# A change to a kernel

A Trainium2 kernel in raw Bass. Each change is traced through the code before it is run; then its result is given, and at the end why.

## The inputs

From the reference program:

~~~python
kernel_name = 'mk_flamingo_gated_d2_seqx_r8_6d2371'
~~~

The reference program's inputs, by name, type and shape:

~~~text
x: float32 [128, 64, 128]
ctx_1024: float32 [128, 64, 128]
g_xattn: float32 [2]
g_ffn: float32 [2]
L0_xattn_ln1_g: float32 [128]
L0_xattn_ln1_b: float32 [128]
L0_xattn_ln2_g: float32 [128]
L0_xattn_ln2_b: float32 [128]
L0_xattn_Wq: float32 [128, 1024]
L0_xattn_Wkv: float32 [128, 2048]
L0_xattn_Wo: float32 [1024, 128]
L0_ffn_Wg: float32 [128, 8]
L0_ffn_bg: float32 [8]
L0_ffn_W1: float32 [8, 128, 512]
L0_ffn_b1: float32 [8, 512]
L0_ffn_W2: float32 [8, 512, 128]
L0_ffn_b2: float32 [8, 128]
L1_xattn_wq: float32 [128, 128]
L1_xattn_bq: float32 [128]
L1_xattn_wk: float32 [128, 128]
L1_xattn_bk: float32 [128]
L1_xattn_wv: float32 [128, 128]
L1_xattn_bv: float32 [128]
L1_xattn_wo: float32 [128, 128]
L1_xattn_bo: float32 [128]
L1_ffn_wg: float32 [8, 128]
L1_ffn_w1: float32 [8, 256, 128]
L1_ffn_w3: float32 [8, 256, 128]
L1_ffn_w2: float32 [8, 128, 256]
~~~

## The kernel

This version passes the check below. Parts that the changes do not touch are left out, as marked.

~~~python
from contextlib import ExitStack
import concourse.bass as bass
from concourse import mybir
from concourse.alu_op_type import AluOpType as ALU
F32 = mybir.dt.float32
F32R = mybir.dt.float32r
ACT = mybir.ActivationFunctionType
AX = mybir.AxisListType
P = 128
B, S, D = 128, 64, 128
TOK = B * S
NT = TOK // P
# ... lines 13 to 20 left out
E0, F0 = 8, 512
H1, DH1 = 16, 8
E1, I1 = 8, 256
MT = 512
NM = TOK // MT
def exists(g, n):
    return (0 <= g < n) if isinstance(g, int) else True
# ... lines 28 to 30 left out
def layer_norm_factors(nc, vec, stats, mean, rstd, tmp, step_done, sqrt_ready):
# ... lines 32 to 40 left out
    step(nc.vector.tensor_scalar(mean, mean, 0.5, None, ALU.mult))
    step(nc.vector.tensor_tensor(arg, m_even, m_odd, ALU.subtract))
    step(nc.vector.tensor_tensor(arg, arg, arg, ALU.mult))
    step(nc.vector.tensor_tensor(var, v_even, v_odd, ALU.add))
    step(nc.vector.tensor_scalar(var, var, 1.0 / P, None, ALU.mult))
    step(nc.vector.scalar_tensor_tensor(var, arg, 0.25, var, ALU.mult, ALU.add))
# ... lines 47 to 49 left out
def factors_again(nc, vec, rstd, tmp, step_done, sqrt_ready):
# ... lines 51 to 57 left out
    step(nc.vector.tensor_tensor(arg, rstd, rstd, ALU.mult))
    step(nc.vector.tensor_tensor(arg, arg, var, ALU.mult))
# ... lines 60 to 62 left out
    step(nc.vector.tensor_tensor(rstd, rstd, var, ALU.mult))
def build(nc, x, ctx_in, g_xattn, g_ffn, ln1_g, ln1_b, ln2_g, ln2_b, wq0, wkv0, wo0,
          gate0, gate0_b, w1_0, b1_0, w2_0, b2_0, wq1, bq1, wk1, bk1, wv1, bv1, wo1, bo1,
          gate1, w1_1, w3_1, w2_1, out):
    with ExitStack() as stack:
        def sem(name):
            return stack.enter_context(nc.semaphore(name))
        def sb(name, shape, dt=F32):
            return stack.enter_context(nc.sbuf_tensor(name, shape, dt))
# ... lines 72 to 82 left out
        with ExitStack() as inner:
            experts_0(nc, inner, sem, gate0, gate0_b, w1_0, b1_0, w2_0, b2_0,
# ... lines 85 to 91 left out
def attention_0(nc, stack, new_sem, x, ctx_in, g_xattn, g_ffn, ln1_g, ln1_b, ln2_g, ln2_b, wq0, wkv0, wo0,
                x_sb, ctx_sb, ident, gates, stats, mean, rstd, tmp, cols):
    def sb(name, shape, dt=F32):
        return stack.enter_context(nc.sbuf_tensor(name, shape, dt))
    def sem(name):
        return new_sem("a0_" + name)
# ... lines 98 to 101 left out
    with ExitStack() as setup:
        def ssb(name, shape, dt=F32):
            return setup.enter_context(nc.sbuf_tensor(name, shape, dt))
# ... lines 105 to 113 left out
        pT = [setup.enter_context(nc.psum_tensor(f"s_pT{i}", [DH0, 4, P], F32)) for i in range(6)]
        pA = setup.enter_context(nc.psum_tensor("s_pA", [P, 4, P], F32))
        pB = setup.enter_context(nc.psum_tensor("s_pB", [P, 4, P], F32))
# ... lines 117 to 126 left out
        block = setup.enter_context(nc.Block())
# ... lines 128 to 130 left out
        def _(sp):
            for i, v in enumerate((g_xattn, g_ffn)):
                sp.dma_start(g_row[:, 2 * i:2 * i + 2],
                             v.rearrange("(a n) -> a n", a=1).broadcast_to([P, 2])).then_inc(gates_in, 16)
            def rows(i):
                sp.dma_start(x_sb[:, i * LT:(i + 1) * LT, :], xv[:, i * LT:(i + 1) * LT, :]).then_inc(rows_in[i], 16)
            rows(0)
            rows(1)
# ... lines 139 to 141 left out
            for i in range(2, NL):
                rows(i)
        @block.gpsimd
        def _(pool):
            for i, v in enumerate((ln1_g, ln1_b, ln2_g, ln2_b)):
# ... lines 147 to 151 left out
            for c in range(4):
                hs = slice(4 * c, 4 * c + 4)
                pool.wait_ge(score_hi_ready, c + 1)
                nc.gpsimd.tensor_tensor(score_lo[:, hs, :], scaled[:], score_hi[:, hs, :].bitcast(F32),
                                        ALU.subtract).then_inc(score_lo_ready, 1)
                pool.wait_ge(valued_ready, 2 * c + 2)
                nc.gpsimd.tensor_tensor(value_lo[:, hs, :], valued[:], value_hi[:, hs, :].bitcast(F32),
                                        ALU.subtract).then_inc(value_lo_ready, 1)
        @block.scalar
        def _(act):
# ... lines 162 to 165 left out
            def take_turned(c):
                for i in range(3):
# ... lines 168 to 170 left out
                    nc.scalar.copy(wT[c % 2][:, i, :, :], pT[3 * (c % 2) + i][:]).then_inc(wT_taken, 1)
# ... lines 172 to 213 left out
        def _(vec):
# ... lines 215 to 222 left out
            for c in range(4):
# ... lines 224 to 227 left out
                nc.vector.tensor_scalar(scaled[:], pA[:], SCALE0, None, ALU.mult).then_inc(scaled_ready, 1)
# ... lines 229 to 254 left out
    def ps(name, shape):
        return stack.enter_context(nc.psum_tensor("a0_" + name, shape, F32))
# ... lines 257 to 278 left out
    block = stack.enter_context(nc.Block())
# ... lines 280 to 294 left out
    def _(pe):
        def split_product(o, w_hi, w_lo, m_hi, m_lo, start=True, stop=True):
            nc.tensor.matmul(o, w_hi, m_hi, start=start, stop=False)
            nc.tensor.matmul(o, w_hi, m_lo, start=False, stop=False)
            return nc.tensor.matmul(o, w_lo, m_hi, start=False, stop=stop)
        def query_chunk(g, j, c):
# ... lines 301 to 305 left out
            for h in range(2):
                last = split_product(p_queries[:, h, :, :], score_hi[:, 2 * c + h, :], score_lo[:, 2 * c + h, :],
                                     latT_hi[j][:], latT_lo[j][:])
            last.then_inc(queries_made, 1)
        def project(g, r):
# ... lines 311 to 314 left out
            for h in (2 * r, 2 * r + 1):
                last = split_product(p_proj[:], value_hi[:, h, :], value_lo[:, h, :], attended_hi[:, h, :, :],
# ... lines 317 to 319 left out
        def steps(g, j):
            for u in range(UN):
# ... lines 322 to 344 left out
                if exists(ga, NG):
# ... lines 346 to 350 left out
                    split_product(p_attended[:], rows_hi[ja][:, ua % GB, :], rows_lo[ja][:, ua % GB, :],
# ... lines 352 to 364 left out
                if u == 5 and exists(g - 2, NG):
                    if exists(g + 1, NG):
                        pe.wait_ge(rows_lo_ready, g + 2)
                    elif exists(g - 3, NG):
# ... lines 369 to 378 left out
    def _(act):
        def take_projection(g):
# ... lines 381 to 383 left out
            nc.scalar.copy(projT[:], p_proj[:]).then_inc(proj_ready, 1)
        def take_queries(g, c):
# ... lines 386 to 388 left out
            nc.scalar.copy(queries[:, c, :, :, :].rearrange("p b h s -> p h b s"),
                           p_queries[:]).then_inc(queries_ready, 1)
        def steps(g, j):
            for u in range(UN):
# ... lines 393 to 398 left out
                if exists(gt, NG):
# ... lines 400 to 402 left out
                    nc.scalar.copy(probsT_hi[u % 2][:], p_probsT[u % 2][:]).then_inc(probsT_hi_ready, 1)
                ga, ua = unit_before(g, u, 3)
                if exists(ga, NG):
# ... lines 406 to 409 left out
                    nc.scalar.copy(attended_hi[:, UN * half:UN * half + UN, b, :],
# ... lines 411 to 419 left out
                if u == 2 and exists(g + 1, NG):
# ... lines 421 to 423 left out
                    nc.scalar.copy(rows_hi[1 - j][:], p_turn[:]).then_inc(rows_hi_ready, 1)
        over_groups(act, steps)
    @block.vector
    def _(vec):
        def steps(g, j):
            for u in range(UN):
                gs, us = unit_before(g, u, 1)
                if exists(gs, NG):
                    k = UN * gs + us
                    vec.wait_ge(exps_ready, k + 1)
                    if exists(gs - 1, NG) or us >= 2:
# ... lines 435 to 441 left out
                if exists(gt, NG):
                    vec.wait_ge(probsT_hi_ready, UN * gt + ut + 1)
                    nc.vector.tensor_tensor(probsT_lo[u % 2][:], p_probsT[u % 2][:], probsT_hi[u % 2][:].bitcast(F32),
                                            ALU.subtract).then_inc(probsT_lo_ready, 1)
                ga, ua = unit_before(g, u, 3)
                if exists(ga, NG):
# ... lines 448 to 450 left out
                    nc.vector.tensor_tensor(attended_lo[:, own, b, :], p_attended[:], attended_hi[:, own, b, :].bitcast(F32),
                                            ALU.subtract).then_inc(attended_lo_ready, 1)
                if u == 1 and exists(g + 1, NG):
# ... lines 454 to 457 left out
                    for kind in range(2):
                        src = p_turn[:, 2 * kind:2 * kind + 2, :].rearrange("p t (two s) -> p (t two) s", two=2)
                        nc.vector.tensor_scalar(kvT[1 - j][:, :, kind, :], src, cols[:, 2 * kind:2 * kind + 1],
                                                cols[:, 2 * kind + 1:2 * kind + 2], ALU.mult, ALU.add).then_inc(kvT_ready, 1)
# ... lines 462 to 465 left out
                if u == 3 and exists(g + 1, NG):
                    vec.wait_ge(rows_hi_ready, g + 2)
                    nc.vector.tensor_tensor(rows_lo[1 - j][:], p_turn[:], rows_hi[1 - j][:].bitcast(F32),
                                            ALU.subtract).then_inc(rows_lo_ready, 1)
# ... lines 470 to 473 left out
                if u == 4 and exists(g + 2, NG):
                    if exists(g + 1, NG):
                        vec.wait_ge(rows_turned, g + 2)
                    for kind, (rows, behind) in enumerate(((ctx_sb, NT), (x_sb, 0))):
                        for t in range(2):
                            tile = 2 * (g + 2) + t
                            factor = bass.ds(tile + behind, 1)
                            last = nc.vector.tensor_scalar(normed[:, 2 * kind + t, :], rows[:, bass.ds(tile, 1), :],
                                                           mean[:, factor], rstd[:, factor],
                                                           ALU.subtract, ALU.mult)
# ... lines 484 to 493 left out
    def _(pool):
        def steps(g, j):
            for u in range(UN):
                gs, us = unit_before(g, u, 1)
                if exists(gs, NG):
                    k = UN * gs + us
                    pool.wait_ge(rsums_ready, k + 1)
                    if exists(gs - 1, NG) or us >= 2:
                        pool.wait_ge(probs_turned, k - 1)
                    nc.gpsimd.tensor_tensor(probs[us % 2][:], exps[us % 2][:],
                                            rsums[us % 2][:].unsqueeze(2).broadcast_to([P, 4, P]),
                                            ALU.mult).then_inc(probs_ready, 1)
                if u == 1 and exists(g + 1, NG):
                    pool.wait_ge(lat_hi_ready, g + 2)
                    nc.gpsimd.tensor_tensor(latT_lo[1 - j][:], kvT[1 - j][:, :, 1, :], latT_hi[1 - j][:].bitcast(F32),
                                            ALU.subtract).then_inc(lat_lo_ready, 1)
        over_groups(pool, steps)
def new_factors(nc, new_sem, tag, stats, mean, rstd, tmp):
    step_done = new_sem(tag + "_ln_step")
    sqrt_ready = new_sem(tag + "_sqrt_ready")
    def on_vector(vec):
        layer_norm_factors(nc, vec, stats, mean, rstd, tmp, step_done, sqrt_ready)
    def on_scalar(act):
        act.wait_ge(step_done, ROOT_AT)
        nc.scalar.activation(tmp[:, 2, :], tmp[:, 0, :], ACT.Sqrt).then_inc(sqrt_ready, 1)
    return on_vector, on_scalar
def expert_weights_0(nc, stack, new_sem, gate0, gate0_b, w1_0, b1_0, w2_0, b2_0, stats, mean, rstd, tmp):
    def sb(name, shape, dt=F32):
# ... lines 522 to 539 stand in the diff
            for n, (i, s) in enumerate(parts):
                dst = views[i][0][:].rearrange("p (e c) m -> p e c m", e=E0)
                for e in range(s * half, (s + 1) * half):
                    sp.dma_start(dst[:, e, :, :], views[i][1][:, e, :, :]).then_inc(weights_in[n], 16)
        @block.gpsimd
        def _(pool):
            pool.dma_start(router[:], gate0).then_inc(small_in, 16)
            pool.dma_start(router_b[:], gate0_b.rearrange("(a n) -> a n", a=1).broadcast_to([P, E0])).then_inc(small_in, 16)
            for e in range(E0):
                pool.dma_start(up_b[:, e, :], b1_0[e, :].rearrange("(c p) -> p c", p=P),
                               allow_slow_non_contiguous=True).then_inc(small_in, 16)
            pool.dma_start(down_b[:], b2_0.rearrange("e f -> f e"), allow_slow_non_contiguous=True).then_inc(small_in, 16)
            pool.wait_ge(small_in, 16 * (E0 + 3))
        @block.scalar
        def _(act):
            factors_scalar(act)
# ... lines 556 to 577 stand in the diff
        raw_router = setup.enter_context(nc.sbuf_tensor("m1_raw_router", [E1, P], F32))
        banks = [setup.enter_context(nc.psum_tensor(f"m1_bank{i}", [P, 4, P], F32)) for i in range(4)]
        weights_in = [new_sem(f"m1_in{i}") for i in range(3)]
        turned = new_sem("m1_turned")
        hi_ready = new_sem("m1_weights_hi")
        lo_ready = new_sem("m1_weights_lo")
        router_turned = new_sem("m1_router_turned")
# ... lines 585 to 591 stand in the diff
                sp.dma_start(raw[i][:].rearrange("p (e c) h -> p e c h", e=E1),
                             w.rearrange("e (c p) h -> p e c h", p=P)).then_inc(weights_in[i], 16)
            sp.dma_start(raw[2][:].rearrange("p (e c) i -> p e (c i)", e=E1),
                         w2_1.rearrange("e h i -> h e i")).then_inc(weights_in[2], 16)
            sp.dma_start(raw_router[:], gate1).then_inc(weights_in[2], 16)
        @block.tensor
        def _(pe):
            for i in range(3):
# ... lines 600 to 611 stand in the diff
            factors_scalar(act)
            for n in range(3 * quads):
                i, q = divmod(n, quads)
                act.wait_ge(turned, n + 1)
                nc.scalar.copy(hi_lo[i][0][:, 4 * q:4 * q + 4, :], banks[n % 4][:]).then_inc(hi_ready, 1)
        @block.vector
        def _(vec):
            factors_vector(vec)
# ... lines 620 to 635 stand in the diff
    ROWS_TURN, LOGITS, SPLIT = (1, 3, 5) if gated else (2, 5, 6)
    GATE_A, GATE_B, GATE_C = (4, 6, 8) if gated else (7, 10, 13)
    GATES_TURN, OUT_TURN, NORM = (11, 14, 15) if gated else (18, 23, 28)
    TT = MT // P
    def sb(name, shape, dt=F32):
        return stack.enter_context(nc.sbuf_tensor(f"{tag}_{name}", shape, dt))
    def sem(name):
        return new_sem(f"{tag}_{name}")
    def ps(name, shape):
        return stack.enter_context(nc.psum_tensor(f"{tag}_{name}", shape, F32))
    normed = sb("normed", [P, TT, D])
    xT = sb("xT", [P, MT])
    xT_hi = [sb(f"xT_hi{j}", [P, MT], F32R) for j in range(2)]
# ... lines 649 to 658 stand in the diff
    acc = [sb(f"acc{j}", [P, MT]) for j in range(2)]
    small = {name: sb(name, [P, TT, n_exp]) for name in ("logits", "shifted", "exps", "soft", "rank", "mask", "weights")}
# ... lines 661 to 667 stand in the diff
    p_out = [ps(f"p_out{i}", [P, MT]) for i in range(2)]
    p_turn = ps("p_turn", [P, MT])
    const_step = sem("const_step")
    normed_ready, rows_turned, xT_ready = sem("normed_ready"), sem("rows_turned"), sem("xT_ready")
    xT_hi_ready, split_ready = sem("xT_hi_ready"), sem("split_ready")
    logits_made, gate_step, exps_ready = sem("logits_made"), sem("gate_step"), sem("exps_ready")
    weights_turned, gatesT_ready = sem("weights_turned"), sem("gatesT_ready")
# ... lines 675 to 683 stand in the diff
    stats_written = sem("stats_written") if out is None else None
# ... lines 685 to 694 stand in the diff
        for g in (-2, -1, 0, 1):
            steps(g, g % 2)
        with engine.Fori(1, NM // 2 - 1) as it:
            for j in range(2):
                steps(2 * it + j, j)
        for g in (NM - 2, NM - 1, NM):
            steps(g, g % 2)
    def gates_wanted(g, e):
        return 16 * (n_exp // GATE_RING * g + e // GATE_RING + 1)
    @block.sync
    def _(sp):
        def steps(g, j):
            if exists(g, NM):
                sp.wait_ge(gatesT_ready, g + 1)
                if exists(g - 2, NM):
                    for i in range(GATE_RING):
                        sp.wait_ge(gate_rows_in[i], gates_wanted(g - 2, n_exp - GATE_RING + i))
                sp.dma_start(gates_dram[j], gatesT[:]).then_inc(gates_stored, 16)
                sp.wait_ge(gates_stored, 16 * (g + 1))
                for e in range(n_exp):
                    if exists(g - 1, NM) or e >= GATE_RING:
                        sp.wait_ge(term_ready, n_exp * g + e + 1 - GATE_RING)
                    sp.dma_start(gate_rows[e % GATE_RING][:],
                                 gates_dram[j][e:e + 1, :].broadcast_to([P, MT])).then_inc(gate_rows_in[e % GATE_RING], 16)
# ... lines 719 to 727 left out
    def _(pe):
        def split_product(o, w, row, hi, lo, first, last_one):
            nc.tensor.matmul(o, w[0][:, row, :], hi, start=first, stop=False)
            nc.tensor.matmul(o, w[0][:, row, :], lo, start=False, stop=False)
            return nc.tensor.matmul(o, w[1][:, row, :], hi, start=False, stop=last_one)
        def turn_gates(g):
            pe.wait_ge(gate_step, STEPS * (g + 1))
            for t in range(TT):
                last = nc.tensor.transpose(p_turn[0:n_exp, t * P:(t + 1) * P], small["weights"][:, t, :], ident[:])
            last.then_inc(weights_turned, 1)
        def steps(g, j):
            first = not exists(g - 1, NM) and exists(g, NM)
            for n in range(N):
                e, c = divmod(n, n_chunks)
                if exists(g, NM):
                    if n == 0:
                        pe.wait_ge(split_ready, g + 1)
                    if gated:
                        if exists(g - 1, NM) or n >= 2:
                            pe.wait_ge(linear_ready, N * g + n - 1)
                        split_product(p_hidden[n % 2][:], up[0], n, xT_hi[j][:], xT_lo[j][:], True, True)
                        split_product(p_hidden[2 + n % 2][:], up[1], n, xT_hi[j][:], xT_lo[j][:], True, True).then_inc(up_made, 1)
                    else:
                        if exists(g - 1, NM) or n >= 4:
                            pe.wait_ge(hidden_ready, N * g + n - 3)
                        split_product(p_hidden[n % 4][:], up[0], n, xT_hi[j][:], xT_lo[j][:], True, True).then_inc(up_made, 1)
# ... lines 754 to 764 stand in the diff
                    pe.wait_ge(normed_ready, g + 2)
                    if exists(g - 2, NM):
                        pe.wait_ge(stream_ready, g - 1)
                    elif exists(g, NM):
                        pe.wait_ge(gatesT_ready, g + 1)
                    for t in range(TT):
                        last = nc.tensor.transpose(p_turn[:, t * P:(t + 1) * P], normed[:, t, :], ident[:])
                    last.then_inc(rows_turned, 1)
                if n == LOGITS and exists(g + 1, NM):
                    pe.wait_ge(xT_ready, g + 2)
                    for t in range(TT):
                        last = nc.tensor.matmul(p_turn[:, t * n_exp:(t + 1) * n_exp], xT[:, t * P:(t + 1) * P], router[:],
                                                start=True, stop=True)
# ... lines 778 to 780 left out
                if n == OUT_TURN and exists(g - 1, NM):
                    pe.wait_ge(added, (n_exp - 1) * g)
# ... lines 783 to 787 left out
                        last = nc.tensor.transpose(p_turn[:, t * P:(t + 1) * P], acc[1 - j][:, t * P:(t + 1) * P], ident[:])
                    last.then_inc(acc_turned, 1)
        over_groups(pe, steps)
    @block.scalar
    def _(act):
        def steps(g, j):
            for n in range(N):
                e, c = divmod(n, n_chunks)
                if exists(g, NM):
                    act.wait_ge(up_made, N * g + n + 1)
                    if gated:
                        if exists(g - 1, NM) or n >= 4:
                            act.wait_ge(hidden_ready, N * g + n - 3)
# ... lines 801 to 816 stand in the diff
                        act.wait_ge(split_ready, g + 1)
                        act.wait_ge(logits_made, g + 1)
                    nc.scalar.copy(xT[:], p_turn[:]).then_inc(xT_ready, 1)
                if n == GATE_A + 1 and exists(g + 1, NM):
                    act.wait_ge(gate_step, STEPS * (g + 1) + STEPS_A)
                    nc.scalar.activation(small["exps"][:], small["shifted"][:], ACT.Exp).then_inc(exps_ready, 1)
# ... lines 823 to 842 stand in the diff
                if exists(gd, NM) and cd == n_chunks - 1 and ed:
                    pool.wait_ge(term_ready, n_exp * gd + ed + 1)
                    if ed > 1:
                        pool.wait_ge(added, (n_exp - 1) * gd + ed - 1)
                    nc.gpsimd.tensor_tensor(acc[jd][:], acc[jd][:], terms[ed % 2][:], ALU.add).then_inc(added, 1)
        over_groups(pool, steps)
    @block.vector
    def _(vec):
        def split_rows(g, j):
            vec.wait_ge(xT_ready, g + 1)
            if exists(g - 2, NM):
                vec.wait_ge(up_made, N * (g - 1))
            nc.vector.tensor_copy(xT_hi[j][:], xT[:]).then_inc(xT_hi_ready, 1)
            vec.wait_ge(xT_hi_ready, g + 1)
            nc.vector.tensor_tensor(xT_lo[j][:], xT[:], xT_hi[j][:].bitcast(F32), ALU.subtract).then_inc(split_ready, 1)
        def gate_steps(g, part):
# ... lines 859 to 864 left out
            def spread(rows):
                return rows[:].unsqueeze(2).broadcast_to([P, TT, n_exp])
            lg = small["logits"][:]
            if part == 0:
                vec.wait_ge(logits_made, g + 1)
                src = p_turn[:, 0:TT * n_exp].rearrange("p (t e) -> p t e", t=TT)
                if router_b is not None:
                    step(nc.vector.tensor_tensor(lg, src, router_b[:].unsqueeze(1).broadcast_to([P, TT, n_exp]), ALU.add))
# ... lines 873 to 876 left out
            if part == 1:
                of_j = lg.unsqueeze(2).broadcast_to([P, TT, n_exp, n_exp])
                of_i = lg.unsqueeze(3).broadcast_to([P, TT, n_exp, n_exp])
                step(nc.vector.tensor_tensor(above[:], of_j, of_i, ALU.is_gt))
                step(nc.vector.tensor_tensor(equal[:], of_j, of_i, ALU.is_equal))
                step(nc.vector.tensor_tensor(equal[:], equal[:],
                                             earlier[:].unsqueeze(1).broadcast_to([P, TT, n_exp, n_exp]), ALU.mult))
                step(nc.vector.tensor_tensor(above[:], above[:], equal[:], ALU.add))
                step(nc.vector.tensor_reduce(small["rank"][:], above[:], AX.X, ALU.add))
            if part == 2:
# ... lines 887 to 889 left out
                step(nc.vector.tensor_tensor(small["soft"][:], small["exps"][:], spread(per_row["rsums"]), ALU.mult))
                step(nc.vector.scalar_tensor_tensor(small["mask"][:], small["rank"][:], 1.5, small["soft"][:],
                                                    ALU.is_lt, ALU.mult))
                step(nc.vector.tensor_reduce(per_row["chosen"][:], small["mask"][:], AX.X, ALU.add))
                step(nc.vector.tensor_scalar(per_row["chosen"][:], per_row["chosen"][:], sum_eps, None, ALU.add))
                step(nc.vector.reciprocal(per_row["rchosen"][:], per_row["chosen"][:]))
                if exists(g - 1, NM):
                    vec.wait_ge(weights_turned, g)
                step(nc.vector.scalar_tensor_tensor(small["weights"][:], small["mask"][:], gates[:, gate_col:gate_col + 1],
                                                    spread(per_row["rchosen"]), ALU.mult, ALU.mult))
        def steps(g, j):
            for n in range(N):
                gh, nh = chunk_before(g, n, 1)
# ... lines 903 to 928 stand in the diff
                if exists(gd, NM) and cd == n_chunks - 1:
                    vec.wait_ge(down_made, N * gd + nd + 1)
                    vec.wait_ge(gate_rows_in[ed % GATE_RING], gates_wanted(gd, ed))
                    if ed == 0:
                        to = acc[jd]
                        if exists(gd - 2, NM):
                            vec.wait_ge(acc_turned, gd - 1)
                    else:
                        to = terms[ed % 2]
                        if ed >= 3:
                            vec.wait_ge(added, (n_exp - 1) * gd + ed - 2)
                        elif exists(gd - 1, NM):
                            vec.wait_ge(added, (n_exp - 1) * gd)
                    bias = down_b[:, ed:ed + 1] if down_b is not None else 0.0
                    nc.vector.scalar_tensor_tensor(to[:], p_out[ed % 2][:], bias, gate_rows[ed % GATE_RING][:],
                                                   ALU.add, ALU.mult).then_inc(term_ready, 1)
                if n == NORM and exists(g + 2, NM):
                    if exists(g + 1, NM):
                        vec.wait_ge(rows_turned, g + 2)
                    for t in range(TT):
                        tile = TT * (g + 2) + t
                        last = nc.vector.tensor_scalar(normed[:, t, :], x_sb[:, bass.ds(tile, 1), :],
                                                       mean[:, bass.ds(tile, 1)], rstd[:, bass.ds(tile, 1)],
                                                       ALU.subtract, ALU.mult)
# ... lines 953 to 955 left out
                    tiles = x_sb[:, bass.ds(TT * (g - 1), TT), :]
                    nc.vector.tensor_tensor(tiles, p_turn[:].rearrange("p (t d) -> p t d", t=TT), tiles,
                                            ALU.add).then_inc(stream_ready, 1)
                if n == OUT_TURN + 3 and exists(g - 1, NM) and out is None:
                    vec.wait_ge(stream_ready, g)
                    for t in range(TT):
                        tile = TT * (g - 1) + t
                        last = nc.vector.bn_stats(stats[:, bass.ds(tile, 1), :], x_sb[:, bass.ds(tile, 1), :])
                    last.then_inc(stats_written, 1)
                if n == SPLIT and exists(g + 1, NM):
                    split_rows(g + 1, 1 - j)
                if n == GATE_A and exists(g + 1, NM):
# ... lines 968 to 974 stand in the diff
                if n == GATES_TURN + 1 and exists(g + 1, NM):
                    vec.wait_ge(weights_turned, g + 2)
                    if exists(g, NM):
                        vec.wait_ge(gates_stored, 16 * (g + 1))
                    nc.vector.tensor_copy(gatesT[:], p_turn[0:n_exp, :]).then_inc(gatesT_ready, 1)
        over_groups(vec, steps)
def experts_0(nc, stack, new_sem, gate0, gate0_b, w1_0, b1_0, w2_0, b2_0, x_sb, ident, gates, stats, mean, rstd, tmp):
    up, down, router, router_b, up_b, down_b = expert_weights_0(
        nc, stack, new_sem, gate0, gate0_b, w1_0, b1_0, w2_0, b2_0, stats, mean, rstd, tmp)
    experts(nc, stack, new_sem, "m0", up, down, router, router_b, up_b, down_b, 1e-8, 2, x_sb, ident, gates, stats, mean, rstd, None)
def experts_1(nc, stack, new_sem, gate1, w1_1, w3_1, w2_1, x_sb, ident, gates, stats, mean, rstd, tmp, out):
    up, down, router = expert_weights_1(nc, stack, new_sem, gate1, w1_1, w3_1, w2_1, ident, stats, mean, rstd, tmp)
    experts(nc, stack, new_sem, "m1", up, down, router, None, None, None, 0.0, 3, x_sb, ident, gates, stats, mean, rstd, out)
def attention_1(nc, stack, new_sem, wq1, bq1, wk1, bk1, wv1, bv1, wo1, bo1, x_sb, ctx_sb, ident, gates, stats, mean, rstd, tmp):
    GU = MT // S
    TT = MT // P
    HH = H1 // 2
    VW = 2 * 2 * DH1 + 2
    def sb(name, shape, dt=F32):
        return stack.enter_context(nc.sbuf_tensor("a1_" + name, shape, dt))
    def sem(name):
        return new_sem("a1_" + name)
    def ps(name, shape):
        return stack.enter_context(nc.psum_tensor("a1_" + name, shape, F32))
# ... lines 999 to 1004 left out
    xT, ctxT = sb("xT", [P, MT]), sb("ctxT", [P, GU, 2, S])
    queries = sb("queries", [P, MT])
    queries_hi = [sb(f"queries_hi{j}", [P, GU, 2, S], F32R) for j in range(2)]
    queries_lo = [sb(f"queries_lo{j}", [P, GU, 2, S], F32R) for j in range(2)]
    keys = sb("keys", [P, MT])
# ... lines 1010 to 1020 left out
    headsT = sb("headsT", [P, MT])
# ... lines 1022 to 1024 left out
    p_headsT = ps("p_headsT", [P, MT])
    p_turn = ps("p_turn", [P, MT])
    p_values = ps("p_values", [P, 4, 4 * 4 * DH1])
    with ExitStack() as setup:
# ... lines 1029 to 1032 left out
        block = setup.enter_context(nc.Block())
        loads = [(w_query, wq1), (w_key, wk1), (w_value, wv1), (w_out, wo1),
                 (b_query, bq1.rearrange("(p a) -> p a", a=1)), (b_key, bk1.rearrange("(p a) -> p a", a=1)),
                 (b_value, bv1.rearrange("(a n) -> a n", a=1).broadcast_to([P, P])), (b_out, bo1.rearrange("(a n) -> a n", a=1).broadcast_to([P, P]))]
# ... lines 1037 to 1055 left out
        def _(vec):
# ... lines 1057 to 1061 left out
            nc.vector.tensor_scalar(w_out[:], w_out[:], gates[:, 1:2], None, ALU.mult)
            nc.vector.tensor_scalar(b_out[:], b_out[:], gates[:, 1:2], None, ALU.mult)
# ... lines 1064 to 1073 left out
    block = stack.enter_context(nc.Block())
# ... lines 1075 to 1085 left out
    def _(pe):
        def steps(g, j):
            nxt = exists(g + 1, NM)
            for u in range(GU):
# ... lines 1090 to 1147 left out
                if u == 5 and exists(g - 1, NM):
# ... lines 1149 to 1151 left out
                    elif exists(g - 2, NM):
# ... lines 1153 to 1166 left out
    def _(act):
        def steps(g, j):
            nxt = exists(g + 1, NM)
            for u in range(GU):
                if u == 4 and exists(g - 1, NM):
# ... lines 1172 to 1174 left out
                    nc.scalar.copy(headsT[:], p_headsT[:]).then_inc(headsT_ready, 1)
                gt, ut = unit_before(g, u, 2)
                if exists(gt, NM):
# ... lines 1178 to 1181 left out
                    nc.scalar.copy(expsT[ut % 2][:], p_expsT[ut % 2][:]).then_inc(expsT_ready, 1)
# ... lines 1183 to 1188 left out
                if u == 0 and nxt:
# ... lines 1190 to 1192 left out
                    nc.scalar.copy(xT[:], p_turn[:]).then_inc(xT_ready, 1)
                if u == 1 and nxt:
# ... lines 1195 to 1197 left out
                    nc.scalar.copy(ctxT[:], p_turn[:].rearrange("p (b s) -> p b s", s=S).unsqueeze(2)
                                   .broadcast_to([P, GU, 2, S])).then_inc(ctxT_ready, 1)
                if u == 2 and nxt:
# ... lines 1201 to 1206 left out
                    for half in range(2):
                        rows = slice(half * S, half * S + S)
                        nc.scalar.activation(queries_hi[1 - j][rows, :, half, :], p_turn[rows, :], ACT.Identity,
                                             bias=b_query[rows, :]).then_inc(queries_hi_ready, 1)
# ... lines 1211 to 1220 left out
    def _(pool):
        def steps(g, j):
            for u in range(GU):
                if u == 5 and exists(g, NM):
                    pool.wait_ge(normed_ready, g + 1)
                    tiles = x_sb[:, bass.ds(TT * g, TT), :]
                    nc.gpsimd.tensor_tensor(tiles, tiles, b_out[:].unsqueeze(1).broadcast_to([P, TT, D]),
# ... lines 1228 to 1230 left out
                if exists(gk, NM):
# ... lines 1232 to 1236 left out
                    for heads_of, part in ((key_heads_hi[uk % 2], keys_hi[jk][:, uk, :].bitcast(F32)),
                                           (key_heads_lo[uk % 2], keys_lo[jk][:, uk, :])):
                        nc.gpsimd.tensor_tensor(heads_of[:], part.unsqueeze(1).broadcast_to([P, HH, S]),
                                                head_mask[:].unsqueeze(2).broadcast_to([P, HH, S]),
                                                ALU.mult).then_inc(key_heads_ready, 1)
        over_groups(pool, steps)
    @block.vector
    def _(vec):
        def steps(g, j):
            nxt = exists(g + 1, NM)
            for u in range(GU):
                if exists(g, NM):
# ... lines 1249 to 1255 left out
                    nc.vector.tensor_tensor(shifted[u % 2][:], p_scores[u % 2][:],
                                            negmax[u % 2][:].unsqueeze(2).broadcast_to([P, HH, S]),
                                            ALU.add).then_inc(shifted_ready, 1)
                gv, uv = unit_before(g, u, 3)
                if exists(gv, NM):
# ... lines 1261 to 1266 left out
                    for half in range(2):
                        rows = slice(half * S, half * S + S)
                        w = 2 * DH1
                        nc.vector.tensor_tensor(
                            heads[uv % 2][rows, half * S:half * S + S].rearrange("p (i jj d) -> p i jj d", i=4, jj=2),
                            p_heads[rows, :, half * w:half * w + w].rearrange("p i (jj d) -> p i jj d", jj=2),
                            rsums[uv % 2][rows, :, :].unsqueeze(3).broadcast_to([S, 4, 2, DH1]),
                            ALU.mult).then_inc(heads_ready, 1)
                if u == 3 and nxt:
# ... lines 1276 to 1278 left out
                    for half in range(2):
                        rows = slice(half * S, half * S + S)
                        nc.vector.tensor_tensor(queries_lo[1 - j][rows, :, half, :],
                                                queries[rows, :].rearrange("p (b s) -> p b s", s=S),
                                                queries_hi[1 - j][rows, :, half, :].bitcast(F32),
                                                ALU.subtract).then_inc(queries_lo_ready, 1)
                if u == 4 and nxt:
# ... lines 1286 to 1288 left out
                    nc.vector.tensor_tensor(keys_lo[1 - j][:], keys[:].rearrange("p (b s) -> p b s", s=S),
                                            keys_hi[1 - j][:].bitcast(F32), ALU.subtract).then_inc(keys_lo_ready, 1)
                if u in (4, 6) and nxt:
# ... lines 1292 to 1295 left out
                    for jj in range(2):
                        rows = slice(jj * S, jj * S + S)
                        for half in range(2):
                            cut = slice(half * S, half * S + S)
                            src = p_values[rows, :, cut].rearrange("p b (i jj d) -> p b i jj d", i=4, jj=2)[:, :, :, jj, :]
                            bias = b_value[rows, cut].rearrange("p (i jj d) -> p i jj d", i=4, jj=2)[:, :, jj, :]
                            at = half * 2 * DH1 + jj * DH1
                            last = nc.vector.tensor_tensor(values[1 - j][rows, 2 * (u - 4):2 * (u - 4) + 4, :, at:at + DH1], src,
                                                           bias.unsqueeze(1).broadcast_to([S, 4, 4, DH1]), ALU.add)
# ... lines 1305 to 1312 left out
                if u == 3 and exists(g + 2, NM):
                    if exists(g + 1, NM):
                        vec.wait_ge(ctx_turned, g + 2)
                    for t in range(TT):
                        tile = TT * (g + 2) + t
                        nc.vector.tensor_scalar(normed[:, t, :], x_sb[:, bass.ds(tile, 1), :],
                                                mean[:, bass.ds(tile, 1)], rstd[:, bass.ds(tile, 1)],
                                                ALU.subtract, ALU.mult)
# ... lines 1321 to 1332 left out
def kernel(**inputs):
# ... lines 1334 to 1338 left out
    for name in _INS:
        a = np.ascontiguousarray(inputs[name])
        arrays[f"in_{name}_dram"] = a
        args.append(nc.dram_tensor(f"in_{name}_dram", a.shape, mybir.dt.from_np(a.dtype), kind="ExternalInput").ap())
# ... lines 1343 to 1346 left out
~~~

## The check

Each version is built for the chip and then run in the instruction-level simulator with its race detector on. The run must end, and the outputs must be finite and agree with the reference within bounds. A version can fail by a data race, a semaphore race, a deadlock, NaN or inf, wrong values, a read of memory that it has not written, or a refusal by the build. The simulator fills memory that was never written with NaN and refuses most reads of bytes that still belong to an earlier tile. The race detector takes semaphore waits and drains, with what follows from them, as order. Queue order serves between TensorE's matmuls and transposes, except in the row-tile case below; on another engine it does not order a compute instruction's write after an earlier compute instruction's read, whatever the distance. It also counts as data races, when nothing orders them, two engines on one PSUM bank and 32-partition quadrant, reads included; two matmuls from different row tiles of one tiling mode into one bank and quadrant; and two Pool instructions in which different Q7 cores both read or both write the same 16 partitions, the cores being counted from each operand's start partition. A wait on an engine's compute instruction covers its earlier compute instructions. Most reads of SBUF or PSUM bytes last written under another tensor's name are refused, padding included.

## Change 1, to the kernel above

~~~diff
--- before.py
+++ after.py
@@ -522,18 +522,18 @@
         return stack.enter_context(nc.sbuf_tensor("m0_" + name, shape, dt))
     n_chunks = F0 // P
     up = [(sb("up_hi", [P, E0 * n_chunks, P], F32R), sb("up_lo", [P, E0 * n_chunks, P], F32R))]
-    down = (sb("down_hi", [P, E0 * n_chunks, P], F32R), sb("down_lo", [P, E0 * n_chunks, P], F32R))
+    down = sb("down", [P, E0 * n_chunks, P])
     router, router_b = sb("router", [P, E0]), sb("router_b", [P, E0])
     up_b, down_b = sb("up_b", [P, E0, n_chunks]), sb("down_b", [P, E0])
     with ExitStack() as setup:
-        raw = [setup.enter_context(nc.sbuf_tensor(f"m0_raw{i}", [P, E0 * n_chunks, P], F32)) for i in range(2)]
+        raw = setup.enter_context(nc.sbuf_tensor("m0_raw", [P, E0 * n_chunks, P], F32))
         weights_in = [new_sem(f"m0_in{i}") for i in range(4)]
         small_in = new_sem("m0_small_in")
         hi_ready = new_sem("m0_weights_hi")
         factors_vector, factors_scalar = new_factors(nc, new_sem, "m0", stats, mean, rstd, tmp)
         block = setup.enter_context(nc.Block())
         half = E0 // 2
-        views = [(raw[0], w1_0.rearrange("e d (c m) -> d e c m", m=P)), (raw[1], w2_0.rearrange("e (c p) f -> p e c f", p=P))]
+        views = [(raw, w1_0.rearrange("e d (c m) -> d e c m", m=P)), (down, w2_0.rearrange("e (c p) f -> p e c f", p=P))]
         parts = [(i, s) for s in range(2) for i in range(2)]
         @block.sync
         def _(sp):
@@ -556,22 +556,23 @@
             for n, (i, s) in enumerate(parts):
                 rows = slice(s * half * n_chunks, (s + 1) * half * n_chunks)
                 act.wait_ge(weights_in[n], 16 * half)
-                nc.scalar.copy((up[0], down)[i][0][:, rows, :], raw[i][:, rows, :]).then_inc(hi_ready, 1)
+                if i == 0:
+                    nc.scalar.copy(up[0][0][:, rows, :], raw[:, rows, :]).then_inc(hi_ready, 1)
         @block.vector
         def _(vec):
             factors_vector(vec)
-            for n, (i, s) in enumerate(parts):
+            for s in range(2):
                 rows = slice(s * half * n_chunks, (s + 1) * half * n_chunks)
-                hi, lo = (up[0], down)[i]
-                vec.wait_ge(hi_ready, n + 1)
-                nc.vector.tensor_tensor(lo[:, rows, :], raw[i][:, rows, :], hi[:, rows, :].bitcast(F32), ALU.subtract)
+                hi, lo = up[0]
+                vec.wait_ge(hi_ready, s + 1)
+                nc.vector.tensor_tensor(lo[:, rows, :], raw[:, rows, :], hi[:, rows, :].bitcast(F32), ALU.subtract)
     return up, down, router, router_b, up_b, down_b
 def expert_weights_1(nc, stack, new_sem, gate1, w1_1, w3_1, w2_1, ident, stats, mean, rstd, tmp):
     def sb(name, shape, dt=F32):
         return stack.enter_context(nc.sbuf_tensor("m1_" + name, shape, dt))
     n_chunks = I1 // P
     up = [(sb(f"up_hi{i}", [P, E1 * n_chunks, P], F32R), sb(f"up_lo{i}", [P, E1 * n_chunks, P], F32R)) for i in range(2)]
-    down = (sb("down_hi", [P, E1 * n_chunks, P], F32R), sb("down_lo", [P, E1 * n_chunks, P], F32R))
+    down = sb("down", [P, E1 * n_chunks, P])
     router = sb("router", [P, E1])
     with ExitStack() as setup:
         raw = [setup.enter_context(nc.sbuf_tensor(f"m1_raw{i}", [P, E1 * n_chunks, P], F32)) for i in range(3)]
@@ -585,7 +586,7 @@
         factors_vector, factors_scalar = new_factors(nc, new_sem, "m1", stats, mean, rstd, tmp)
         block = setup.enter_context(nc.Block())
         quads = E1 * n_chunks // 4
-        hi_lo = [up[0], up[1], down]
+        hi_lo = [up[0], up[1], (down, None)]
         @block.sync
         def _(sp):
             for i, w in enumerate((w1_1, w3_1)):
@@ -600,12 +601,14 @@
                 pe.wait_ge(weights_in[i], 32 if i == 2 else 16)
                 for q in range(quads):
                     n = quads * i + q
-                    if n >= 4:
+                    if n - 4 >= 2 * quads:
+                        pe.wait_ge(hi_ready, n - 3)
+                    elif n >= 4:
                         pe.wait_ge(lo_ready, n - 3)
                     for b in range(4):
                         last = nc.tensor.transpose(banks[n % 4][:, b, :], raw[i][:, 4 * q + b, :], ident[:])
                     last.then_inc(turned, 1)
-            pe.wait_ge(lo_ready, 3 * quads - 3)
+            pe.wait_ge(hi_ready, 3 * quads - 3)
             nc.tensor.transpose(banks[0][:, 0, 0:E1], raw_router[:], ident[0:E1, 0:E1]).then_inc(router_turned, 1)
         @block.scalar
         def _(act):
@@ -620,16 +623,17 @@
             for n in range(3 * quads):
                 i, q = divmod(n, quads)
                 hi, lo = hi_lo[i]
-                vec.wait_ge(hi_ready, n + 1)
-                nc.vector.tensor_tensor(lo[:, 4 * q:4 * q + 4, :], banks[n % 4][:], hi[:, 4 * q:4 * q + 4, :].bitcast(F32),
-                                        ALU.subtract).then_inc(lo_ready, 1)
+                if i < 2:
+                    vec.wait_ge(hi_ready, n + 1)
+                    nc.vector.tensor_tensor(lo[:, 4 * q:4 * q + 4, :], banks[n % 4][:], hi[:, 4 * q:4 * q + 4, :].bitcast(F32),
+                                            ALU.subtract).then_inc(lo_ready, 1)
             vec.wait_ge(router_turned, 1)
             nc.vector.tensor_copy(router[:], banks[0][:, 0, 0:E1])
     return up, down, router
 def experts(nc, stack, new_sem, tag, up, down, router, router_b, up_b, down_b, sum_eps, gate_col,
             x_sb, ident, gates, stats, mean, rstd, out):
     n_exp = 8
-    n_chunks = down[0].shape[1] // n_exp
+    n_chunks = down.shape[1] // n_exp
     gated = up_b is None
     N = n_exp * n_chunks
     LAG = 4 if gated else 5
@@ -649,10 +653,8 @@
     xT_lo = [sb(f"xT_lo{j}", [P, MT], F32R) for j in range(2)]
     silu = [sb(f"silu{i}", [P, MT]) for i in range(4)] if gated else None
     linear = [sb(f"linear{i}", [P, MT]) for i in range(4)] if gated else None
-    hidden = [sb(f"hidden{i}", [P, MT]) for i in range(4)]
     RING = 8
-    hidden_hi = [sb(f"hidden_hi{i}", [P, MT], F32R) for i in range(RING)]
-    hidden_lo = [sb(f"hidden_lo{i}", [P, MT], F32R) for i in range(RING)]
+    hidden = [sb(f"hidden{i}", [P, MT]) for i in range(RING)]
     GATE_RING = 4
     gate_rows = [sb(f"gate_rows{i}", [P, MT]) for i in range(GATE_RING)]
     terms = [sb(f"terms{i}", [P, MT]) for i in range(2)]
@@ -661,7 +663,6 @@
     per_row = {name: sb(name, [P, TT]) for name in ("negmax", "sums", "rsums", "chosen", "rchosen")}
     above, equal = sb("above", [P, TT, n_exp, n_exp]), sb("equal", [P, TT, n_exp, n_exp])
     earlier = sb("earlier", [P, n_exp, n_exp])
-    ones = sb("ones", [P, 1])
     gatesT = sb("gatesT", [n_exp, MT])
     gates_dram = [nc.dram_tensor(f"{tag}_gates_dram{j}", (n_exp, MT), F32, kind="Internal").ap() for j in range(2)]
     p_hidden = [ps(f"p_hidden{i}", [P, MT]) for i in range(4)]
@@ -675,9 +676,7 @@
     gates_stored = sem("gates_stored")
     gate_rows_in = [sem(f"gate_rows_in{i}") for i in range(GATE_RING)]
     up_made, linear_ready, hidden_ready = sem("up_made"), sem("linear_ready") if gated else None, sem("hidden_ready")
-    own_hi_ready = sem("own_hi_ready") if not gated else None
-    act_hi_ready = sem("act_hi_ready") if not gated else None
-    hi_ready, lo_ready, down_made = sem("hi_ready"), sem("lo_ready"), sem("down_made")
+    down_made = sem("down_made")
     term_ready, added = sem("term_ready"), sem("added")
     acc_turned, stream_ready = sem("acc_turned"), sem("stream_ready")
     stored = sem("stored") if out is not None else None
@@ -685,10 +684,6 @@
     block = stack.enter_context(nc.Block())
     STEPS_A, STEPS_B, STEPS_C = 3, 5, 8
     STEPS = STEPS_A + STEPS_B + STEPS_C
-    def on_pool(n):
-        return gated or n % 2 == 0
-    def on_scalar(n):
-        return not gated and n % 4 == 1
     def chunk_before(g, n, lag):
         return (g, n - lag) if n >= lag else (g - 1, n - lag + N)
     def over_groups(engine, steps):
@@ -754,11 +749,11 @@
                 gd, nd = chunk_before(g, n, LAG)
                 if exists(gd, NM):
                     ed, cd = divmod(nd, n_chunks)
-                    pe.wait_ge(lo_ready, N * gd + nd + 1)
+                    pe.wait_ge(hidden_ready, N * gd + nd + 1)
                     if cd == 0 and (exists(gd - 1, NM) or ed >= 2):
                         pe.wait_ge(term_ready, n_exp * gd + ed - 1)
-                    split_product(p_out[ed % 2][:], down, nd, hidden_hi[nd % RING][:], hidden_lo[nd % RING][:],
-                                  cd == 0, cd == n_chunks - 1).then_inc(down_made, 1)
+                    nc.tensor.matmul(p_out[ed % 2][:], down[:, nd, :], hidden[nd % RING][:],
+                                     start=cd == 0, stop=cd == n_chunks - 1).then_inc(down_made, 1)
                 if n == 1 and first:
                     turn_gates(g)
                 if n == ROWS_TURN and exists(g + 1, NM):
@@ -801,16 +796,10 @@
                         nc.scalar.activation(silu[n % 4][:], p_hidden[n % 2][:], ACT.Silu)
                         nc.scalar.copy(linear[n % 4][:], p_hidden[2 + n % 2][:]).then_inc(linear_ready, 1)
                     else:
-                        if exists(g - 1, NM) or n >= 4:
-                            act.wait_ge(lo_ready, N * g + n - 3)
-                        nc.scalar.activation(hidden[n % 4][:], p_hidden[n % 4][:], ACT.Gelu_apprx_tanh,
+                        if exists(g - 1, NM) or n >= RING:
+                            act.wait_ge(down_made, N * g + n + 1 - RING)
+                        nc.scalar.activation(hidden[n % RING][:], p_hidden[n % 4][:], ACT.Gelu_apprx_tanh,
                                              bias=up_b[:, e, c:c + 1]).then_inc(hidden_ready, 1)
-                gs, ns = chunk_before(g, n, 1)
-                if exists(gs, NM) and on_scalar(ns):
-                    act.wait_ge(hidden_ready, N * gs + ns + 1)
-                    if exists(gs - 1, NM) or ns >= RING:
-                        act.wait_ge(down_made, N * gs + ns + 1 - RING)
-                    nc.scalar.copy(hidden_hi[ns % RING][:], hidden[ns % 4][:]).then_inc(act_hi_ready, 1)
                 if n == ROWS_TURN + 1 and exists(g + 1, NM):
                     act.wait_ge(rows_turned, g + 2)
                     if exists(g, NM):
@@ -823,20 +812,12 @@
         over_groups(act, steps)
     @block.gpsimd
     def _(pool):
-        nc.gpsimd.memset(ones[:], 1.0).then_inc(const_step, 1)
         nc.gpsimd.memset(earlier[:], 1.0).then_inc(const_step, 1)
-        pool.wait_ge(const_step, 2)
+        pool.wait_ge(const_step, 1)
         nc.gpsimd.affine_select(out=earlier[:], in_=earlier[:], compare_op=ALU.is_gt, fill=0.0, base=0,
                                 pattern=[[1, n_exp], [-1, n_exp]], channel_multiplier=0).then_inc(const_step, 1)
         def steps(g, j):
             for n in range(N):
-                if exists(g, NM) and on_pool(n):
-                    k = N * g + n
-                    pool.wait_ge(hidden_ready, k + 1)
-                    if exists(g - 1, NM) or n >= RING:
-                        pool.wait_ge(down_made, k + 1 - RING)
-                    nc.gpsimd.tensor_tensor(hidden_hi[n % RING][:], hidden[n % 4][:], ones[:].broadcast_to([P, MT]),
-                                            ALU.mult).then_inc(hi_ready, 1)
                 gd, nd = chunk_before(g, n, LAG + 1)
                 jd = j if n > LAG else 1 - j
                 ed, cd = divmod(nd, n_chunks)
@@ -903,26 +884,10 @@
                 if gated and exists(gh, NM):
                     k = N * gh + nh
                     vec.wait_ge(linear_ready, k + 1)
-                    if exists(gh - 1, NM) or nh >= 4:
-                        vec.wait_ge(lo_ready, k - 3)
-                    nc.vector.tensor_tensor(hidden[nh % 4][:], silu[nh % 4][:], linear[nh % 4][:],
+                    if exists(gh - 1, NM) or nh >= RING:
+                        vec.wait_ge(down_made, k + 1 - RING)
+                    nc.vector.tensor_tensor(hidden[nh % RING][:], silu[nh % 4][:], linear[nh % 4][:],
                                             ALU.mult).then_inc(hidden_ready, 1)
-                gl, nl = chunk_before(g, n, 2)
-                if exists(gl, NM):
-                    if gated:
-                        vec.wait_ge(hi_ready, N * gl + nl + 1)
-                    elif on_pool(nl):
-                        vec.wait_ge(hi_ready, N // 2 * gl + nl // 2 + 1)
-                    elif on_scalar(nl):
-                        vec.wait_ge(act_hi_ready, N // 4 * gl + nl // 4 + 1)
-                    else:
-                        vec.wait_ge(hidden_ready, N * gl + nl + 1)
-                        if exists(gl - 1, NM) or nl >= RING:
-                            vec.wait_ge(down_made, N * gl + nl + 1 - RING)
-                        nc.vector.tensor_copy(hidden_hi[nl % RING][:], hidden[nl % 4][:]).then_inc(own_hi_ready, 1)
-                        vec.wait_ge(own_hi_ready, N // 4 * gl + nl // 4 + 1)
-                    nc.vector.tensor_tensor(hidden_lo[nl % RING][:], hidden[nl % 4][:], hidden_hi[nl % RING][:].bitcast(F32),
-                                            ALU.subtract).then_inc(lo_ready, 1)
                 gd, nd = chunk_before(g, n, LAG + 1)
                 jd = j if n > LAG else 1 - j
                 ed, cd = divmod(nd, n_chunks)
@@ -968,7 +933,7 @@
                     gate_steps(g + 1, 0)
                 if n == GATE_B and exists(g + 1, NM):
                     if not exists(g, NM):
-                        vec.wait_ge(const_step, 3)
+                        vec.wait_ge(const_step, 2)
                     gate_steps(g + 1, 1)
                 if n == GATE_C and exists(g + 1, NM):
                     gate_steps(g + 1, 2)
~~~

### Trace

1. Hunks in diff order:
 - Weights 0: `down` becomes one F32 tensor filled by DMA. There is a single `raw`. `hi_ready` is incremented only for i == 0, and vector loops over s.
 - Weights 1: `down` is F32, and `hi_lo[2]` is `(down, None)`. The waits of the bank ring change, vector skips i == 2, and the router transpose waits on `hi_ready`.
 - `experts`: `n_chunks` comes from `down.shape[1]`. `hidden` becomes a ring of 8. `hidden_hi`, `hidden_lo`, `ones` and their semaphores go.
 - Tensor: the down product is one F32 matmul behind `hidden_ready`.
 - Scalar: Gelu writes `hidden[n % RING]` behind `down_made`, and its hi copy goes.
 - Pool: the `ones` memset and hi product go, and the `const_step` counts shrink.
 - Vector: the gated product goes to the ring of 8 behind `down_made`, the lo block goes, and the const wait becomes 2.

2. Weights 0, sizes. E0 = 8, F0 = 512 and P = 128 give n_chunks = 4 and half = 4. `parts` is (0,0), (1,0), (0,1), (1,1). Sync issues 4 DMAs per part, each adding 16, to `weights_in[n]`. For i = 1 the destination is `down[:].rearrange(...)`, viewed as [P, e, c, m], and the source is F32. Who waits for these bytes? Scalar still runs `act.wait_ge(weights_in[n], 16 * half)` for all four n, so 64 is awaited for parts 1 and 3 as well. The block then ends before the experts block begins. The old code's last vector subtracts also carried no increment, so their visibility used that same block end. `down` has landed.

3. Weights 0, counts. Scalar increments `hi_ready` at n = 0 and n = 2, total 2. Vector waits for 1 at s = 0 and 2 at s = 1. Rows are 0:16, then 16:32. Each wait matches the copy of the same rows, and `raw` was awaited by that copy, so the subtract follows the load too. Only scalar increments the semaphore.

4. Weights 1, ring. E1 = 8 and I1 = 256 give n_chunks = 2 and quads = 4, so n runs 0..11. The branch `if n - 4 >= 2 * quads` needs n >= 12 and is never taken. Can `lo_ready >= n - 3` now be unreachable? Vector increments for n = 0..7, total 8. Tensor needs 1 at n = 4, 5 at n = 8 and 8 at n = 11. All are reachable. For n = 8..11 the previous user of the bank is n = 4..7, with i = 1, which vector did read. That vector read waited on `hi_ready`, so the scalar read of the same bank is covered too.

5. Weights 1, tail. `pe.wait_ge(hi_ready, 3 * quads - 3)` is 9, the scalar copy n = 8, which read bank 0. The router transpose then overwrites bank 0. Could vector still be reading it? Its last read of bank 0 is n = 4, covered by `lo_ready >= 5` before the transpose n = 8. Scalar copies n = 9..11 touch banks 1, 2 and 3, while vector's router copy reads bank 0 after `router_turned`. The PSUM page of the Trainium skill puts collisions at one bank and quadrant, so these do not meet. `hi_lo[i][0]` is `down` for scalar, and vector unpacks `None` without using it.

6. Shapes of the down matmul. `down[:, nd, :]` is [128, 128] F32, with nd = e * n_chunks + c matching both fills. The moving operand is [128, 512] F32, and the output is 512 fp32, one bank. The TensorE page of the Trainium skill gives 128×512 as the moving maximum for every dtype. Both operands are F32, as in the unchanged logits matmul. `start=cd == 0, stop=cd == n_chunks - 1` bounds each group, and each p_out tile holds a whole bank, so no other start clears its bits. A full F32 product replaces the three-term split, so accuracy should not fall.

7. Ungated ring, N = 32, LAG = 5. Scalar at n = 0..7 of g = 0 writes without a ring wait, into eight fresh slots. At n = 8 it waits for `down_made >= 1`, chunk 0, the last reader of slot 0. At g = 1, n = 0 it waits for 32 + 1 - 8 = 25, chunk 24, whose slot is 24 % 8 = 0. At g = 15, n = 31 it waits for 480 + 31 + 1 - 8 = 504, chunk 503, slot 7. Each matches. The reader waits `hidden_ready >= N*gd + nd + 1`, the exact chunk. Removed readers of `hidden` on pool, scalar and vector no longer need protection.

8. Ungated PSUM. Tensor reuses `p_hidden[n % 4]` behind `hidden_ready >= N*g + n - 3`: n = 4 needs 1, the Gelu of chunk 0. That Gelu is the sole reader.

9. Gated ring, N = 16, LAG = 4. Vector produces chunk k behind `linear_ready >= k + 1`, which covers the earlier Silu on scalar. From k = 8 it waits for `down_made >= k - 7`, chunk k - 8. Silu and linear slots are four deep: scalar waits `hidden_ready >= N*g + n - 3`, so n = 4 needs chunk 0 multiplied. Both depths are respected. In the next group k = 16 waits for 9, chunk 8, slot 0.

10. Is there a cycle? Ungated scalar at n needs down chunk n - 8, which tensor issues in step n - 3, before `up` n. Tensor at step n needs hidden chunk n - 5 for down. Gated vector at step n writes chunk n - 1 and needs down chunk n - 9, issued in tensor step n - 5. That down needs only the hidden of n - 9. `term_ready` waits concern chunks two experts back. Scalar at step 3 waits `rows_turned` from tensor step 2, whose down work precedes it and uses the prior group's hidden. None of these waits looks forward.

11. Orders that the removed blocks might have supplied. `terms` reuse keeps its `added` waits, and `acc` reuse keeps `acc_turned`. Pool adds keep `term_ready` and the `added` chain. `p_out` reuse keeps `term_ready`, `xT_hi/lo` reuse keeps `up_made >= N*(g-1)`, and `xT` reuse keeps `split_ready` and `logits_made`. `p_turn` turns keep `xT_ready`, `stream_ready` and `gatesT_ready`. The waits before the output turn at the left-out lines are not changed. `normed` reuse keeps `rows_turned`. None relied on `lo_ready`.

12. Constants. The pool memset of `earlier` raises `const_step` to 1, pool waits for 1, and affine_select makes it 2. Vector waits for 2 at g = -1 before reading `earlier`. The first wait cannot be met by another increment. No printed line still reads `ones`, `hidden_hi` or `own_hi_ready`.

13. Space: the hidden buffers shrink from 20 tiles to 8, and the down pairs halve. A sum is unnecessary.

14. Forecast: no fault was found. The riskiest new access is scalar's and vector's rewriting of `hidden[n % RING]` while tensor reads it directly, closed by `down_made, ... + 1 - RING`. Next is the router transpose into bank 0, closed by `hi_ready` at 9 together with the earlier `lo_ready` at 5. The version is expected to pass.

Verdict before the run: it passes the check (chance of passing: 93 in 100).

### Result

The version passed the check. It also gave the right result on a Trainium2 chip.

## Why change 1 passed

A near version deadlocked:

~~~text
DeadlockException: Deadlock detected!
simulate(): machine quiescent with 27 timeline(s) still parked — deadlock:
  core 0 I-3907: parked on SemWait { wait: SyncWait { sync_type: semaphore, id: 168, ant_name: Some("m0_gatesT_ready"), wait_mode: sem_ge_imm, wait_value: Some(1), wait_reg: None }, receive_overhead_ns: 0 }
  core 0 I-4117: parked on SemWait { wait: SyncWait { sync_type: semaphore, id: 165, ant_name: Some("m0_gate_step"), wait_mode: sem_ge_imm, wait_value: Some(16), wait_reg: None }, receive_overhead_ns: 29 }
[cut]
~~~

From that version to this one:

~~~diff
--- before.py
+++ after.py
@@ -934,5 +934,5 @@
                 if n == GATE_B and exists(g + 1, NM):
                     if not exists(g, NM):
-                        vec.wait_ge(const_step, 3)
+                        vec.wait_ge(const_step, 2)
                     gate_steps(g + 1, 1)
                 if n == GATE_C and exists(g + 1, NM):
~~~

The easiest place to break is the count on `const_step`. Removing the `ones` memset takes away one of three increments, so only the `earlier` memset and `affine_select` remain. Both waits must drop with them: `pool.wait_ge(const_step, 1)` and `vec.wait_ge(const_step, 2)`.

The near version kept `vec.wait_ge(const_step, 3)`, which nothing can meet. At g = -1 vector does the 3 steps of part 0 and stops before part 1. The message shows the result: a wait for `m0_gate_step` at 16, which matches `STEPS * (g + 1)` with 3 + 5 + 8 at g = 0, and a wait for `m0_gatesT_ready` at 1. Which instructions these are is likely: `turn_gates(0)` on tensor, and sync's wait at g = 0 for the second, since tensor's own `gatesT_ready` wait at n = 2 comes after `turn_gates(0)` at n = 1. Vector's own parked line is not in the printed part.

The deciding rule is in the code: a `wait_ge` value must not exceed the increments that can come before it.

The rewritten ring holds too. `down_made, N * g + n + 1 - RING` makes the writer of slot `n % RING` wait for the matmul that read it, and the gated form does the same with `k + 1 - RING`.

The trace in hindsight. The forecast was right. Step 12 decided the place the near version broke: two increments remain, pool waits for 1 and vector for 2. Steps 7, 9 and 10 close the ring of 8, recounted at 1, 25 and 504 for the ungated form and 1 and 9 for the gated one. Steps 4 and 5 close the bank ring: 8 vector increments cover the wait of 8 at n = 11, and 9 names the copy n = 8. Step 11 leaves the waits before the output turn to left-out lines, which the diff does not alter. The result settles the doubt over accuracy in step 6, for these inputs, in the simulator and on the chip.

To carry over. When a change deletes an instruction that increments a shared setup semaphore, recount the increments that remain and compare every wait on that semaphore, on every engine, with those of them that can come before it.
